# A change to a kernel

A Trainium2 kernel in Tile. Each change is traced through the code before it is run; then its result is given, and at the end why.

## The inputs

From the reference program:

~~~python
kernel_name = 'mk_xattn_ffn_d1_seqx_r4_fa3e8d'
~~~

The reference program's inputs, by name, type and shape:

~~~text
x: float32 [8, 256, 512]
fside_S2_0: float32 [256]
ctx_2048: float32 [8, 256, 512]
L0_xattn_k: float32 [32, 512]
L0_ffn_gate_w: float32 [8, 512]
L0_ffn_shared_wg: float32 [704, 512]
L0_ffn_shared_wu: float32 [704, 512]
L0_ffn_shared_wd: float32 [512, 704]
L0_ffn_exp_wg: float32 [8, 352, 512]
L0_ffn_exp_wu: float32 [8, 352, 512]
L0_ffn_exp_wd: float32 [8, 512, 352]
~~~

## The kernel

This version passes the check below.

~~~python
from contextlib import ExitStack
import concourse.bass as bass
import concourse.tile as tile
from concourse import mybir
from concourse.masks import make_identity
from concourse._compat import with_exitstack
F32 = mybir.dt.float32
I32 = mybir.dt.int32
AF = mybir.ActivationFunctionType
ALU = mybir.AluOpType
AX = mybir.AxisListType
PE = mybir.EngineType.PE
P = 128
B, D, L = 8, 256, 512
NH = 8
H = D // NH
NT = 16
R = D // NT
NTOK = NT * P
NLB = L // P
NCHUNK = 4
TPC = NT // NCHUNK
TC = TPC * P
NEXP = 8
FF = 352
F_TILES = [(0, 128), (128, 128), (256, 96)]
SFF = 2 * FF
NSF = 6
LAST = SFF % P
NGU = 2 * NLB * FF
NWD = len(F_TILES) * L
NBLK = 2 * NTOK // P + NEXP - 1
CPE = NTOK // P
NSURE = NBLK - 3
Q = 32
NQ = P // Q
HP = P // 2
SIN, SOUT = (0, 1, 0, 1), (0, 1, 1, 0)
BIN = (2, 3, 0, 1)
STRAIGHT, TURNED = (6, 7, 2, 3, 2, 5, 4), (4, 5, 3, 2)
TZ = [(d, d - 1) for d in STRAIGHT] + [(d - 1, d) for d in TURNED] + [(1, 0), (0, 1)]
NTZ = len(TZ) * HP
TZ_AT = {(0, 3): 0, (2, 3): 2, (0, 1): 3, (0, 2): 5, (1, 3): 7, (1, 2): 9}
TZ_10, TZ_01 = 11, 12
EPS = 1e-5
CTXBUFS, TZBUFS = 5, 3
WARM = 6
SCALE = 2.5
@with_exitstack
def tile_xattn_moe(
    ctx: ExitStack,
    tc: tile.TileContext,
    x: bass.AP,
    xv: bass.AP,
    cT: bass.AP,
    toep: bass.AP,
    skip: bass.AP,
    gwT: bass.AP,
    sgu: bass.AP,
    sd: bass.AP,
    egu: bass.AP,
    ed: bass.AP,
    out: bass.AP,
):
    nc = tc.nc
    V, G, A, T, S = nc.vector, nc.gpsimd, nc.scalar, nc.tensor, nc.sync
    ctx.enter_context(tc.manual_schedule())
    PS = bass.MemoryType.PSUM
    def pool(name, bufs=1, stack=ctx, **kw):
        return stack.enter_context(tc.tile_pool(name=name, bufs=bufs, **kw))
    shared_scope, conv_scope, ps_scope = ExitStack(), ExitStack(), ExitStack()
    const = pool("const")
    small = pool("small", 2)
    dram = pool("dram", space=bass.MemoryType.DRAM)
    rows = pool("rows", 4)
    shp = pool("shp", stack=shared_scope)
    cvp = pool("cvp", 3, stack=conv_scope, side="right")
    ps_acc = pool("ps_acc", 3, stack=ps_scope, space=PS)
    ps_tp = pool("ps_tp", 2, stack=ps_scope, space=PS)
    x1, x2, ctxT, tzs = {}, {}, {}, {}
    def load_tile(t):
        if t < NT:
            x1[t] = cvp.tile([P, L], F32, tag="x1", name=f"x1_{t}")
            S.dma_start(out=x1[t], in_=xv[t])
            ctxT[t] = cvp.tile([P, NLB + 2, B, R], F32, tag="ctx", name=f"ctxT_{t}", bufs=CTXBUFS)
            S.dma_start(out=ctxT[t], in_=cT[t])
    def load_residual(t):
        if 0 <= t < NT:
            x2[t] = shp.tile([P, L], F32, tag="x2", name=f"x2_{t}", bufs=9)
            S.dma_start(out=x2[t], in_=x[t])
    def load_toeplitz(h):
        if h < H:
            tzs[h] = cvp.tile([P, NTZ], F32, tag="tz", name=f"tz_{h}", bufs=TZBUFS)
            S.dma_start(out=tzs[h], in_=toep[h])
    load_tile(0)
    load_toeplitz(0)
    load_tile(1)
    load_toeplitz(1)
    ones = const.tile([P, P], F32, name="ones")
    G.memset(ones, 1.0)
    filler = rows.tile([P, 2 * P], F32, tag="xg", name="filler")
    G.memset(filler, 0.0)
    ident = const.tile([P, P], F32, name="ident")
    make_identity(nc, ident)
    skip_sb = const.tile([P, D], F32, name="skip_sb")
    S.dma_start(out=skip_sb, in_=skip.partition_broadcast(P))
    gw_sb = const.tile([P, NLB, 32], F32, name="gw_sb")
    G.memset(gw_sb, 0.0)
    S.dma_start(out=gw_sb[:, :, :NEXP], in_=gwT.rearrange("(k p) e -> p k e", p=P))
    load_tile(2)
    rank = const.tile([P, NEXP], F32, name="rank")
    base = const.tile([P, NEXP], F32, name="base")
    for e in range(NEXP):
        G.memset(rank[:, e : e + 1], float(NEXP - e))
        G.memset(base[:, e : e + 1], float(NTOK * e))
    upper = const.tile([P, P], F32, name="upper")
    G.memset(upper, 1.0)
    G.affine_select(
        out=upper,
        in_=upper,
        pattern=[[1, P]],
        compare_op=ALU.is_gt,
        fill=0.0,
        base=0,
        channel_multiplier=-1,
    )
    def iota(name, n, step, mult, base=0, dtype=F32):
        t = const.tile([P, n], dtype, name=name)
        G.iota(
            t,
            pattern=[[step, n]],
            base=base,
            channel_multiplier=mult,
            allow_small_or_imprecise_dtypes=True,
        )
        return t
    tokoff = iota("tokoff", NT, P, 1, base=-NTOK)
    lane = iota("lane", 1, 0, 1)
    blockno = iota("blockno", NBLK, 1, 0)
    thresh = iota("thresh", CPE, P, 0)
    quarter = const.tile([P, 1], F32, name="quarter")
    for q in range(NQ):
        G.memset(quarter[q * Q : (q + 1) * Q], float(q))
    place = const.tile([P, NEXP], F32, name="place")
    G.tensor_copy(place, base)
    xn_d = dram.tile([NTOK + P, L], F32, name="xn_d")
    xv_d = [dram.tile([P, L], F32, name=f"xv_d{t}") for t in range(NT)]
    NCOL = NEXP * CPE
    table = dram.tile([P * NCOL, 2], F32, name="table")
    zero = rows.tile([P, L], F32, tag="xg", name="zero")
    G.memset(zero, 0.0)
    S.dma_start(out=table.rearrange("(p c) f -> p (c f)", p=P), in_=zero[:, : 2 * NCOL])
    S.dma_start(out=xn_d[NTOK:, :], in_=zero)
    S.dma_start(out=out[NTOK:, :], in_=zero)
    entries = const.tile([P, NCHUNK, TPC, 2, 2], F32, name="entries")
    masks = []
    for n in range(2):
        G.tensor_copy(
            entries[:, :, :, n, 0], tokoff.rearrange("p (c i) -> p c i", c=NCHUNK)
        )
        masks.append(const.tile([P, 2 * TPC + 1, NEXP], F32, name=f"mask{n}"))
        G.memset(masks[n], 0.0)
    wsh = shp.tile([P, NLB, 2 * SFF], F32, name="wsh")
    wshd = shp.tile([P, NSF, L], F32, name="wshd")
    def load_shared():
        S.dma_start(out=wsh, in_=sgu)
        S.dma_start(
            out=wshd[:, : NSF - 1], in_=sd[: (NSF - 1) * P].rearrange("(t p) d -> p t d", p=P)
        )
        for half in range(2):
            S.dma_start(
                out=wshd[half * LAST : (half + 1) * LAST, NSF - 1], in_=sd[(NSF - 1) * P :]
            )
    def stats(mv, n, src):
        st = small.tile([P, V.BN_STATS_DIM], F32, tag="st", name=f"st{n}")
        V.bn_stats(st, src)
        V.bn_aggr(mv, st)
    eps = const.tile([P, 1], F32, name="eps")
    G.memset(eps, EPS)
    def root(n, var, scale):
        r = small.tile([P, 1], F32, tag="rstd", name=f"rstd{n}", bufs=3)
        A.activation(r, var, AF.Sqrt, scale=scale, bias=eps)
        return r
    def sums_of(src, scratch, n):
        mean = small.tile([P, 1], F32, tag="mean", name=f"mean{n}")
        var = small.tile([P, 1], F32, tag="var", name=f"var{n}")
        A.activation(scratch, src, AF.Identity, accum_out=mean)
        A.mul(mean, mean, -1.0 / L)
        A.activation(scratch, src, AF.Square, bias=mean, accum_out=var)
        return mean, root(n, var, 1.0 / L)
    def bias_of(n, mean, r):
        nb = small.tile([P, 1], F32, tag="nb", name=f"nb{n}", bufs=3)
        A.mul(nb, mean, r)
        return r, nb
    def rstd_of(mv, n):
        r = root(n, mv[:, 1:2], 1.0)
        V.reciprocal(r, r)
        nb = small.tile([P, 1], F32, tag="nb", name=f"nb{n}", bufs=3)
        V.scalar_tensor_tensor(nb, mv[:, 0:1], -1.0, r, ALU.mult, ALU.mult)
        return r, nb
    def normed(xn, src, rb):
        A.activation(xn, src, AF.Identity, scale=rb[0], bias=rb[1])
    def transposed(dst, src, n):
        pt = ps_tp.tile([P, NLB, P], F32, tag="tp", name=f"pt{n}")
        for k in range(NLB):
            T.transpose(pt[:, k, :], src[:, k * P : (k + 1) * P], ident)
        A.copy(dst, pt)
    vT, convT, xfT, xn1, xn2 = {}, {}, {}, {}, {}
    def make_vT(t):
        vT[t] = cvp.tile([P, NLB, B, R], F32, tag="vT", name=f"vT_{t}")
        transposed(vT[t].rearrange("p k b r -> p k (b r)"), xn1.pop(t), f"v_{t}")
    xq = {}
    def quarters(key, rows_d):
        xq[key] = cvp.tile([P, NQ, P], F32, tag="xq", name=f"xq_{key[0]}{key[1]}", bufs=3)
        for q in range(NQ):
            S.dma_start(
                out=xq[key][q * Q : (q + 1) * Q],
                in_=rows_d[:, q * P : (q + 1) * P].rearrange("(c b) m -> b c m", b=Q),
            )
    def squares_T(dst, key):
        V.transpose(
            dst.rearrange("p k (c b) -> p c k b", b=Q),
            xq.pop(key).rearrange("p c (k a) -> p c k a", a=Q),
        )
    ahead = {}
    def first_sums(t):
        if t >= NT:
            return
        xn1[t] = cvp.tile([P, NQ, NLB, Q], F32, tag="xn1", name=f"xn1_{t}", bufs=2)
        ahead[t] = sums_of(x1[t], xn1[t].rearrange("p s k a -> p (s k a)"), f"1_{t}")
    def first_norm(t):
        mean, r = ahead.pop(t)
        V.reciprocal(r, r)
        rb = bias_of(f"1_{t}", mean, r)
        xn = xn1.pop(t)
        normed(xn, x1.pop(t).rearrange("p (k s a) -> p s k a", s=NQ, a=Q), rb)
        A.dma_start(out=xv_d[t], in_=xn.rearrange("p s k a -> p (s k a)"))
    def square_vT(t):
        vT[t] = cvp.tile([P, NLB, B, R], F32, tag="vT", name=f"vT_{t}")
        squares_T(vT[t].rearrange("p k b r -> p k (b r)"), ("v", t))
    def second_norm(t, rb):
        xn = cvp.tile([P, L], F32, tag="xn2", name=f"xn2_{t}", bufs=2)
        normed(xn, x2[t], rb)
        A.dma_start(out=xn_d[t * P : (t + 1) * P, :], in_=xn)
        if t < NT - 1:
            return
        xn2[t] = cvp.tile([P, NLB, NQ, Q], F32, tag="xn1", name="xn2_kqa", bufs=2)
        A.copy(xn2[t], xn.rearrange("p (q k a) -> p k q a", q=NQ, a=Q))
    def xfT_of(t):
        c, i = divmod(t, TPC)
        if i == 0:
            xfT[c] = shp.tile([P, NLB, TPC, P], F32, tag="xfT", name=f"xfT_{c}", bufs=2)
        return xfT[c][:, :, i, :]
    def square_xfT(t):
        squares_T(xfT_of(t), ("f", t))
    def make_xfT(t):
        transposed(xfT_of(t), xn2.pop(t).rearrange("p k q a -> p (k q a)"), f"f_{t}")
    kvs = {}
    def head_cols(h):
        t, hh = divmod(h, 2)
        return t, slice(hh * NH, (hh + 1) * NH)
    def make_kv(h):
        if h >= H:
            return
        t, cols = head_cols(h)
        kv = cvp.tile([P, NLB, B, NH, NH], F32, tag="kv", name=f"kv_{h}")
        for mb in range(NLB):
            at = BIN.index(mb)
            G.tensor_tensor(
                kv[:, mb],
                vT[t][:, at, :, cols].unsqueeze(2).to_broadcast([P, B, NH, NH]),
                ctxT[t][:, at, :, cols].unsqueeze(3).to_broadcast([P, B, NH, NH]),
                ALU.mult,
            )
        kvs[h] = kv
    def conv_products(h):
        kv, tz = kvs.pop(h).rearrange("p k b j i -> p k (b j i)"), tzs.pop(h)
        pss = [
            ps_acc.tile([P, 2, B, NH, NH], F32, tag="acc", name=f"cv_{h}_{n}") for n in range(2)
        ]
        banks = [pss[lb // 2][:, lb % 2].rearrange("p b j i -> p (b j i)") for lb in range(NLB)]
        half = slice(0, HP), slice(HP, P)
        whole = slice(0, P)
        left = [[lb + 1] * 2 for lb in range(NLB)]
        def product(lb, mb, at, rows, cols):
            here = [n for n in range(2) if cols.start <= n * HP < cols.stop]
            first = left[lb][here[0]] == lb + 1
            for n in here:
                left[lb][n] -= 1
            T.matmul(
                banks[lb][cols],
                lhsT=tz[rows, at * HP : (at + len(here)) * HP],
                rhs=kv[rows, mb],
                start=first,
                stop=left[lb][here[0]] == 0,
            )
        def diagonal():
            for lb in range(NLB):
                product(lb, lb, TZ_01 if SIN[lb] else TZ_10, whole, half[1 - SOUT[lb]])
            for lb in range(NLB):
                product(lb, lb, TZ_10 if SIN[lb] else TZ_01, half[SIN[lb]], half[SOUT[lb]])
        if h == 0:
            order = [(0, 1), (0, 2), (0, 3), (1, 2), (1, 3), None, (2, 3)]
        else:
            order = [None, (0, 1), (0, 2), (1, 2), (0, 3), (1, 3), (2, 3)]
        for pair in order:
            if pair is None:
                diagonal()
            else:
                mb, lb = pair
                product(lb, mb, TZ_AT[pair], whole, whole)
        return pss
    def weigh(h, n, ps):
        t, cols = head_cols(h)
        if h % 2 == 0 and n == 0:
            convT[t] = cvp.tile([P, NLB, B, R], F32, tag="conv", name=f"convT_{t}")
        prod = cvp.tile([P, 2 * B, NH, NH], F32, tag="prod", name=f"prod_{h}_{n}", bufs=1)
        two = slice(2 * n, 2 * n + 2)
        V.tensor_tensor(
            prod,
            ps.rearrange("p k b j i -> p (k b) j i"),
            ctxT[t][:, 2 + 2 * n : 4 + 2 * n, :, cols]
            .rearrange("p k b i -> p (k b) i")
            .unsqueeze(2)
            .to_broadcast([P, 2 * B, NH, NH]),
            ALU.mult,
        )
        V.tensor_reduce(
            convT[t][:, two, :, cols].rearrange("p k b j -> p (k b) j"), prod, AX.X, ALU.add
        )
    skips, sums = {}, {}
    BY_HEAD = "p k b (h i) -> p (k b h) i"
    def skip_products(t):
        if t >= NT:
            return
        s = cvp.tile([P, NLB, B, R], F32, tag="skip", name=f"skip_{t}")
        G.tensor_tensor(s, vT[t], ctxT[t][:, :NLB], ALU.mult)
        flat = s.rearrange("p k b r -> p (k b) r")
        G.tensor_tensor(
            flat,
            flat,
            skip_sb[:, t * R : (t + 1) * R].unsqueeze(1).to_broadcast([P, NLB * B, R]),
            ALU.mult,
        )
        skips[t] = s
    def skip_sum(t):
        if t >= NT:
            return
        n = 2 * B * 2
        sums[t] = small.tile([P, 3 * n], F32, tag="w", name=f"w_{t}")
        V.tensor_reduce(
            sums[t][:, : 2 * n], skips[t].rearrange(BY_HEAD, i=NH), AX.X, ALU.add
        )
    def skip_turn(t):
        if t >= NT:
            return
        n = 2 * B * 2
        for half in range(2):
            A.copy(
                sums[t][half * HP : (half + 1) * HP, 2 * n :],
                sums[t][(1 - half) * HP : (2 - half) * HP, :n],
            )
    def skip_spread(t):
        if t >= NT:
            return
        G.tensor_tensor(
            skips[t].rearrange(BY_HEAD, i=NH),
            ctxT[t][:, 2:].rearrange(BY_HEAD, i=NH),
            sums.pop(t)[:, 2 * B * 2 :].unsqueeze(2).to_broadcast([P, NLB * B * 2, NH]),
            ALU.mult,
        )
    def add_skip(t):
        V.tensor_tensor(convT[t], convT[t], skips.pop(t), ALU.add)
    res = {}
    def residual_T(t):
        pt = ps_tp.tile([P, NLB, P], F32, tag="tp", name=f"ptr_{t}")
        for k in range(NLB):
            T.transpose(pt[:, k, :], convT[t][:, k].rearrange("p b r -> p (b r)"), ident)
        res[t] = pt
    def add_residual(t):
        V.tensor_tensor(x2[t], x2[t], res.pop(t).rearrange("p k l -> p (k l)"), ALU.add)
    lg, plT, picks = {}, {}, {}
    scatters = []
    def route_logits(c):
        pl = ps_tp.tile([P, TC], F32, tag="tp", name=f"pl_{c}")
        for k in range(NLB):
            T.matmul(
                pl[32 * k : 32 * (k + 1)],
                lhsT=gw_sb[:, k, :],
                rhs=xfT[c][:, k].rearrange("p i t -> p (i t)"),
                start=True,
                stop=True,
            )
        lg[c] = small.tile([P, TC], F32, tag="lg", name=f"lg_{c}")
        A.copy(lg[c], pl)
    def route_T(c):
        plT[c] = ps_tp.tile([P, TPC, P], F32, tag="tp", name=f"plT_{c}")
        for i in range(TPC):
            T.transpose(plT[c][:, i, :], lg[c][:, i * P : (i + 1) * P], ident)
    shape = [P, TPC, NEXP]
    def along(t):
        return t.unsqueeze(2).to_broadcast(shape)
    def route_scores(c):
        logit = small.tile(shape, F32, tag="logit", name=f"logit_{c}")
        V.tensor_reduce(
            logit,
            plT[c].rearrange("p i (k e) -> p i e k", k=NLB)[:, :, :NEXP, :],
            AX.X,
            ALU.add,
        )
        A.activation(plT[c][:, :, :NEXP], logit, AF.Sigmoid)
    def route_pick(c):
        def rt(name, s=shape, dtype=F32):
            return small.tile(s, dtype, tag=name, name=f"{name}_{c}")
        ps = plT.pop(c)
        def pt(n, m=NEXP):
            return ps[:, :, 32 * n : 32 * n + m]
        score, left, key = pt(0), pt(1), pt(2)
        best = rt("best", [P, TPC])
        top, sel = [], []
        for n in range(2):
            src = left if n else score
            top.append(rt(f"top{n}", [P, TPC]))
            sel.append(rt(f"sel{n}"))
            V.tensor_reduce(top[n], src, AX.X, ALU.max)
            V.tensor_tensor(key, src, along(top[n]), ALU.is_equal)
            V.tensor_tensor(key, key, rank.unsqueeze(1).to_broadcast(shape), ALU.mult)
            V.tensor_reduce(best, key, AX.X, ALU.max)
            V.tensor_tensor(sel[n], key, along(best), ALU.is_equal)
            if n == 0:
                V.scalar_tensor_tensor(left, sel[0], -2.0, score, ALU.mult, ALU.add)
        second, den = pt(3, 1)[:, :, 0], ps[:, :, 3 * 32 + 1]
        V.tensor_reduce(second, left, AX.X, ALU.max)
        V.tensor_tensor(den, top[0], second, ALU.add)
        V.tensor_scalar(den, den, 1e-20, 1.0 / SCALE, ALU.add, ALU.mult)
        V.reciprocal(den, den)
        entry = entries[:, c]
        for n in range(2):
            V.tensor_tensor(entry[:, :, n, 1], top[n], den, ALU.mult)
        mask = masks[c % 2]
        V.tensor_tensor(key, key, along(best), ALU.is_equal)
        V.tensor_tensor(mask[:, TPC : 2 * TPC], sel[0], key, ALU.add)
        picks[c] = (sel, entry, mask)
    ranks = {}
    def route_ranks(c):
        _, _, mask = picks[c]
        ps = ps_tp.tile([P, TPC + 1, NEXP], F32, tag="tp", name=f"rk_{c}")
        for n in range(TPC + 1):
            T.matmul(
                ps.rearrange("p i e -> p (i e)"),
                lhsT=ones if n else upper,
                rhs=mask[:, TPC - n : 2 * TPC + 1 - n].rearrange("p i e -> p (i e)"),
                start=(n == 0),
                stop=(n == TPC),
            )
        ranks[c] = ps
    def route_places(c):
        def rt(name, s=shape, dtype=F32):
            return small.tile(s, dtype, tag=name, name=f"{name}_{c}")
        sel, entry, _ = picks.pop(c)
        ps = ranks.pop(c)
        pos = ps[:, :TPC]
        V.tensor_tensor(pos, pos, place.unsqueeze(1).to_broadcast(shape), ALU.add)
        V.tensor_tensor(place, place, ps[:, TPC], ALU.add)
        for n in range(2):
            at, to = rt("at"), rt(f"to{n}", [P, TPC], I32)
            V.tensor_tensor(at, pos, sel[n], ALU.mult)
            with nc.allow_low_precision(reason="whole numbers below 2**14"):
                V.tensor_reduce(to, at, AX.X, ALU.add)
            for i in range(TPC):
                ins = G.indirect_dma_start(
                    out=table,
                    out_offset=bass.IndirectOffsetOnAxis(ap=to[:, i : i + 1], axis=0),
                    in_=entry[:, i, n, :],
                    in_offset=None,
                    bounds_check=P * NCOL - 1,
                    oob_is_err=True,
                )
                tc.declare_no_dep(ins.ins, group="table", reason="no two rows have one place")
                tc.add_to_no_dep_group("table", ins.ins)
                scatters.append(ins)
    hTs = {}
    owed = []
    def up_step(c, ft):
        if ft == 0:
            hTs[c] = shp.tile([P, NSF, TC], F32, tag="hT", name=f"hT_{c}")
        rhs = [xfT[c][:, k].rearrange("p i t -> p (i t)") for k in range(NLB)]
        pair = ps_acc.tile([P, 2, TC], F32, tag="acc", name=f"gu_{c}_{ft}")
        def product(n, m0, m):
            ps = pair[:, n]
            for k in range(NLB):
                T.matmul(
                    ps, lhsT=wsh[:, k, m0 : m0 + m], rhs=rhs[k], start=(k == 0), stop=(k == NLB - 1)
                )
            return ps
        if ft < NSF - 1:
            w = P
            g = product(0, ft * 2 * P, P)
            u = product(1, ft * 2 * P + P, P)
        else:
            w = LAST
            g = product(0, ft * 2 * P, 2 * w)
            u = g[w:]
        sg = shp.tile([P, TC], F32, tag="sg", name=f"sg_{c}_{ft}", bufs=2)
        A.activation(sg[:w], g[:w], AF.Sigmoid)
        def rest():
            V.tensor_tensor(sg[:w], sg[:w], g[:w], ALU.mult)
            if ft < NSF - 1:
                V.tensor_tensor(hTs[c][:, ft, :], sg, u, ALU.mult)
                return
            for half in range(2):
                V.tensor_tensor(
                    by_half(hTs[c][half * w : (half + 1) * w, ft], half),
                    by_half(sg[:w], half),
                    by_half(u, half),
                    ALU.mult,
                )
        owed.append(rest)
    def by_half(a, half):
        return a.rearrange("p (i h t) -> p i h t", h=2, t=P)[:, :, half]
    pair, both = [], []
    def down_step(c, i):
        t = c * TPC + i
        if i % 2 == 0:
            both.append(ps_acc.tile([P, 2, L], F32, tag="acc", name=f"dn_{t}"))
        ps = both[-1][:, i % 2]
        for ft in range(NSF - 1):
            T.matmul(
                ps,
                lhsT=hTs[c][:, ft, i * P : (i + 1) * P],
                rhs=wshd[:, ft, :],
                start=(ft == 0),
                stop=False,
            )
        pair.append((t, ps))
        if i % 2 == 0:
            return
        for half, (tt, pp) in enumerate(pair):
            at = slice(half * LAST, (half + 1) * LAST)
            j = tt - c * TPC
            T.matmul(
                pp,
                lhsT=hTs[c][at, NSF - 1, j * P : (j + 1) * P],
                rhs=wshd[at, NSF - 1, :],
                start=False,
                stop=True,
            )
        ready = pair[:]
        pair.clear()
        def rest():
            for tt, pp in ready:
                V.tensor_tensor(x2[tt], pp, x2[tt], ALU.add)
                S.dma_start(out=out[tt * P : (tt + 1) * P, :], in_=x2[tt])
        owed.append(rest)
    steps = []
    for c in range(NCHUNK):
        steps += [(8 * c + 10, up_step, c, ft) for ft in range(NSF)]
        steps += [(8 * c + 10, down_step, c, i) for i in range(TPC)]
    def settle():
        while owed:
            owed.pop(0)()
    def block_experts():
        def g(name, s, dtype=F32):
            return const.tile(s, dtype, name=name)
        V.tensor_tensor(place, place, base, ALU.subtract)
        full = g("full", [P, NEXP, CPE])
        V.tensor_tensor(
            full,
            place.unsqueeze(2).to_broadcast([P, NEXP, CPE]),
            thresh.unsqueeze(1).to_broadcast([P, NEXP, CPE]),
            ALU.is_gt,
        )
        nblk = g("nblk", [P, NEXP])
        V.tensor_reduce(nblk, full, AX.X, ALU.add)
        V.tensor_scalar_max(nblk, nblk, 1.0)
        ends = g("ends", [P, NEXP])
        V.tensor_copy(ends[:, 0:1], nblk[:, 0:1])
        for e in range(1, NEXP):
            V.tensor_tensor(ends[:, e : e + 1], ends[:, e - 1 : e], nblk[:, e : e + 1], ALU.add)
        gap = g("gap", [P, NEXP])
        V.tensor_scalar(gap, nblk, -1.0, float(CPE), ALU.mult, ALU.add)
        full_k = [P, NBLK, NEXP - 1]
        past = g("past", full_k)
        V.tensor_tensor(
            past,
            blockno.unsqueeze(2).to_broadcast(full_k),
            ends[:, : NEXP - 1].unsqueeze(1).to_broadcast(full_k),
            ALU.is_ge,
        )
        ek = g("ek", [P, NBLK], I32)
        with nc.allow_low_precision(reason="whole numbers below 8"):
            V.tensor_reduce(ek, past, AX.X, ALU.add)
        V.tensor_tensor(
            past, past, gap[:, : NEXP - 1].unsqueeze(1).to_broadcast(full_k), ALU.mult
        )
        col = g("col", [P, NBLK])
        V.tensor_reduce(col, past, AX.X, ALU.add)
        V.tensor_tensor(col, col, blockno, ALU.add)
        pick = g("pick", [P, NBLK])
        V.tensor_scalar(pick, col, lane, None, ALU.is_equal)
        used = g("used", [P, 1], I32)
        V.tensor_copy(used, ends[:, NEXP - 1 :])
        return ek, pick, used
    def load_table():
        tab = const.tile([P, P, 2], F32, name="tab")
        ins = S.dma_start(
            out=tab.rearrange("p b f -> p (b f)"),
            in_=table.rearrange("(p b) f -> p (b f)", b=P),
        )
        for s in scatters:
            tc.add_manual_dep(
                ins.ins,
                s.ins.name,
                mybir.DependencyInfo(mybir.DependencyClass.Sync, mybir.DependencyReason.DATA),
                reason="the table's rows come from all of them",
            )
        return tab
    def slots(tab, pick):
        def g(name, s, dtype=F32):
            return const.tile(s, dtype, name=name)
        by_quarter = g("by_quarter", [P, NQ, NQ, Q])
        V.tensor_copy(
            by_quarter,
            tab[:, :, 0]
            .rearrange("p (c b) -> p c b", b=Q)
            .unsqueeze(2)
            .to_broadcast([P, NQ, NQ, Q]),
        )
        ps = ps_tp.tile([P, 2 + NQ, NBLK], F32, tag="tp", name="slots_ps")
        for f in range(2):
            T.matmul(ps[:, f, :], lhsT=tab[:, :, f], rhs=pick, start=True, stop=True)
        for c in range(NQ):
            T.matmul(
                ps[:, 2 + c, :],
                lhsT=by_quarter[:, c].rearrange("p q b -> p (q b)"),
                rhs=pick,
                start=True,
                stop=True,
            )
        spare = g("spare", [P, NBLK])
        V.tensor_scalar(spare, ps[:, 0, :], 0.0, lane, ALU.is_equal, ALU.mult)
        row = g("row", [P, NBLK], I32)
        V.scalar_tensor_tensor(row, ps[:, 0, :], float(NTOK), spare, ALU.add, ALU.add)
        gate = g("gate", [P, NBLK])
        V.tensor_copy(gate, ps[:, 1, :])
        src = g("src", [P, NQ, NBLK], I32)
        for c in range(NQ):
            V.tensor_scalar_add(spare, ps[:, 2 + c, :], float(NTOK))
            V.tensor_scalar(src[:, c], spare, float(NQ), quarter, ALU.mult, ALU.add)
        return src, row, gate
    def first_of_all(t):
        mv = small.tile([P, V.BN_AGGR_DIM], F32, tag="mv", name=f"mvp_{t}")
        stats(mv, f"p_{t}", x1[t])
        xn1[t] = cvp.tile([P, L], F32, tag="xn1", name=f"xn1_{t}", bufs=2)
        normed(xn1[t], x1.pop(t), rstd_of(mv, f"p_{t}"))
    first_of_all(0)
    warm = ps_acc.tile([P, 2, L], F32, tag="acc", name="warm")[:, 0, : 2 * P]
    for _ in range(WARM):
        T.matmul(warm, lhsT=ones, rhs=filler, start=True, stop=True)
    make_vT(0)
    make_kv(0)
    first_of_all(1)
    skip_products(0)
    make_kv(1)
    todo = iter(steps)
    done = 0
    def step():
        nonlocal done
        _, f, *a = next(todo)
        f(*a)
        done += 1
    for h in range(H):
        t, odd = divmod(h, 2)
        load_toeplitz(h + 2)
        if not odd:
            load_tile(t + 3)
            load_residual(t - 1)
        elif t == NT - 1:
            load_residual(t)
        if h == 3:
            load_shared()
        if not odd:
            first_sums(t + 2)
        elif t + 2 < NT:
            first_norm(t + 2)
            quarters(("v", t + 2), xv_d[t + 2])
        c, r = divmod(h - 10, 8)
        if c >= 0 and r == 2:
            route_scores(c)
        settle()
        pss = conv_products(h)
        weigh(h, 0, pss[0])
        if odd and t > 0:
            add_residual(t - 1)
            mv = small.tile([P, V.BN_AGGR_DIM], F32, tag="mv", name=f"mv_{h}")
            stats(mv, f"2_{t}", x2[t - 1])
            rt = root(f"2_{t}", mv[:, 1:2], 1.0)
            V.reciprocal(rt, rt)
            nb = small.tile([P, 1], F32, tag="nb", name=f"nb2_{t}", bufs=3)
            V.tensor_scalar(nb, mv[:, 0:1], rt, -1.0, ALU.mult, ALU.mult)
            second_norm(t - 1, (rt, nb))
            quarters(("f", t - 1), xn_d[(t - 1) * P : t * P, :])
        if not odd and t > 0:
            add_skip(t - 1)
            if t + 1 < NT:
                square_vT(t + 1)
            if t > 1:
                square_xfT(t - 2)
        if c >= 0:
            if r == 2:
                route_pick(c)
            if r == 4:
                route_places(c)
        weigh(h, 1, pss[1])
        if odd or h == 0:
            skip_sum(t + odd)
            skip_turn(t + odd)
        if h == 0:
            make_vT(1)
        if not odd:
            skip_spread(t)
        make_kv(h + 2)
        if not odd:
            skip_products(t + 1)
        while done < min((h - 9) * 5 // 4, len(steps)) and steps[done][0] <= h:
            settle()
            step()
        if not odd and t > 0:
            residual_T(t - 1)
        if c >= 0:
            if r == 0:
                route_logits(c)
            if r == 1:
                route_T(c)
            if r == 3:
                route_ranks(c)
    last_t, last_c = NT - 1, NCHUNK - 1
    settle()
    add_skip(last_t)
    square_xfT(last_t - 1)
    step()
    residual_T(last_t)
    settle()
    add_residual(last_t)
    mv = small.tile([P, V.BN_AGGR_DIM], F32, tag="mv", name="mv_last")
    stats(mv, "2_last", x2[last_t])
    second_norm(last_t, rstd_of(mv, "_last"))
    step()
    make_xfT(last_t)
    conv_scope.close()
    wgu_pool = pool("wgu", side="right", reuse_waits="tile")
    wgu_sb = wgu_pool.tile([P, NEXP, NGU], F32, name="wgu_sb")
    for e in range(NEXP):
        S.dma_start(out=wgu_sb[:, e], in_=egu[e])
    step()
    assert done == len(steps) - NSF - TPC
    route_logits(last_c)
    settle()
    step()
    route_T(last_c)
    route_scores(last_c)
    route_pick(last_c)
    settle()
    step()
    route_ranks(last_c)
    route_places(last_c)
    ek, pick, used = block_experts()
    tab = load_table()
    settle()
    for _ in range(3):
        step()
        settle()
    src, row, gate = slots(tab, pick)
    step()
    settle()
    xn_q = xn_d.rearrange("t (q l) -> (t q) l", q=NQ)
    xgs, xTs, eks = {}, {}, {}
    def gather(k):
        if k >= NBLK:
            return
        xgs[k] = rows.tile([P, NQ, P], F32, tag="xg", name=f"xg_{k}")
        for c in range(NQ):
            G.indirect_dma_start(
                out=xgs[k][:, c, :],
                out_offset=None,
                in_=xn_q,
                in_offset=bass.IndirectOffsetOnAxis(ap=src[:, c, k : k + 1], axis=0),
                bounds_check=(NTOK + P) * NQ - 1,
                oob_is_err=True,
            )
    def load_ek(k):
        if k < NBLK:
            eks[k] = nc.values_load(
                ek[0:1, k : k + 1], engines=[PE], min_val=0, max_val=min(k, NEXP - 1),
                skip_runtime_bounds_check_because="a block's expert is a count of at most seven",
            )
    def block_T(k):
        if k >= NBLK:
            return
        xTs[k] = rows.tile([P, NLB, NQ, Q], F32, tag="xT", name=f"xT_{k}", bufs=3)
        V.transpose(
            xTs[k].rearrange("p k c b -> p c k b"),
            xgs.pop(k).rearrange("p c (k a) -> p c k a", a=Q),
        )
    AHEAD = 2
    for k in range(AHEAD + 2):
        gather(k)
    for k in range(AHEAD):
        load_ek(k)
    for k in range(TPC):
        step()
        settle()
        if k <= AHEAD:
            block_T(k)
    ps_scope.close()
    shared_scope.close()
    wd_pool = pool("wd", reuse_waits="tile")
    wd_sb = wd_pool.tile([P, NEXP, NWD], F32, name="wd_sb")
    for e in range(NEXP):
        wde = wd_sb[:, e].rearrange("p (t d) -> p t d", d=L)
        S.dma_start(
            out=wde[:, 0:2, :], in_=ed[e, 0 : 2 * P].rearrange("(t p) d -> p t d", p=P)
        )
        S.dma_start(out=wde[: FF - 2 * P, 2, :], in_=ed[e, 2 * P : FF])
    blk = pool("blk", 3, reuse_waits="tile")
    ps_b = pool("ps_b", 2, space=PS, reuse_waits="tile")
    NF = len(F_TILES)
    hs, hTb = {}, {}
    def block_up(k, last):
        n = min(k + 1, NEXP)
        ps = ps_b.tile([P, 2, L], F32, tag="up", name=f"up_{k}")
        wk = wgu_sb[:, :n].rearrange("p e f -> p (e f)")
        for m in range(2):
            for j in range(NLB):
                T.matmul(
                    ps[:, m, :FF],
                    lhsT=xTs[k][:, j].rearrange("p c b -> p (c b)"),
                    rhs=wk[:, bass.ds(eks[k] * NGU + (m * NLB + j) * FF, FF)],
                    start=(j == 0),
                    stop=(j == NLB - 1),
                )
        hk = blk.tile([P, FF], F32, tag="h", name=f"h_{k}")
        A.activation(hk, ps[:, 0, :FF], AF.Sigmoid)
        V.tensor_tensor(hk, hk, ps[:, 0, :FF], ALU.mult)
        xTs.pop(k)
        if not last:
            V.tensor_tensor(hk, hk, ps[:, 1, :FF], ALU.mult)
            hs[k] = hk
            return
        hp = blk.tile([P, NF, NQ, Q], F32, tag="hp", name=f"hp_{k}", bufs=1)
        for q0, q1, n in ((0, NQ - 1, NF), (NQ - 1, NQ, NF - 1)):
            squares = slice(q0 * NF * Q, (q0 * NF + (q1 - q0) * n) * Q)
            V.tensor_tensor(
                hp[:, :n, q0:q1].rearrange("p t q a -> p q t a"),
                hk[:, squares].rearrange("p (q t a) -> p q t a", t=n, a=Q),
                ps[:, 1, squares].rearrange("p (q t a) -> p q t a", t=n, a=Q),
                ALU.mult,
            )
        hs[k] = hp
    def last_hT(k):
        hp = hs.pop(k).rearrange("p t q a -> p (t q a)")
        pt = ps_b.tile([P, NF, P], F32, tag="dn", name=f"hT_ps_{k}")
        hT = blk.tile([P, NF, NQ, Q], F32, tag="hT", name=f"hTb_{k}")
        for ft, (f0, fw) in enumerate(F_TILES):
            T.transpose(pt[:fw, ft], hp[:, f0 : f0 + fw], ident)
        A.copy(hT[:, : NF - 1].rearrange("p t c b -> p t (c b)"), pt[:, : NF - 1])
        V.tensor_copy(hT[:fw, NF - 1].rearrange("p c b -> p (c b)"), pt[:fw, NF - 1])
        hTb[k] = hT
    def block_hT(k):
        hk = hs.pop(k)
        hT = blk.tile([P, NF, NQ, Q], F32, tag="hT", name=f"hTb_{k}")
        for c in range(NQ):
            for q in range(NQ):
                n = min(NF, FF // Q - q * NF)
                V.transpose(
                    hT[q * Q : (q + 1) * Q, :n, c],
                    hk[c * Q : (c + 1) * Q, q * NF * Q : (q * NF + n) * Q].rearrange(
                        "p (t a) -> p t a", a=Q
                    ),
                )
        hTb[k] = hT
    def block_down(k):
        n = min(k + 1, NEXP)
        ps = ps_b.tile([P, L], F32, tag="dn", name=f"y_{k}")
        wk = wd_sb[:, :n].rearrange("p e f -> p (e f)")
        hT = hTb.pop(k)
        for ft, (_, fw) in enumerate(F_TILES):
            T.matmul(
                ps,
                lhsT=hT[:fw, ft].rearrange("p c b -> p (c b)"),
                rhs=wk[:fw, bass.ds(eks[k] * NWD + ft * L, L)],
                start=(ft == 0),
                stop=(ft == NF - 1),
            )
        y = blk.tile([P, L], F32, tag="y", name=f"ys_{k}", bufs=3)
        A.activation(y, ps, AF.Copy, scale=gate[:, k : k + 1])
        G.indirect_dma_start(
            out=out,
            out_offset=bass.IndirectOffsetOnAxis(ap=row[:, k : k + 1], axis=0),
            in_=y,
            in_offset=None,
            bounds_check=NTOK + P - 1,
            oob_is_err=True,
            compute_op=ALU.add,
        )
    def blocks(first, end):
        for k in range(first, end):
            if k + AHEAD < end:
                load_ek(k + AHEAD)
                if k > first:
                    block_T(k + AHEAD)
            if k + AHEAD + 2 < end:
                gather(k + AHEAD + 2)
            if k < end - 1:
                block_up(k, False)
                block_hT(k)
                if k - 2 >= first:
                    block_down(k - 2)
            else:
                block_down(k - 2)
                block_up(k, True)
                block_down(k - 1)
                last_hT(k)
                block_down(k)
    more = nc.values_load(
        used[0:1, 0:1], min_val=NEXP, max_val=NBLK,
        skip_runtime_bounds_check_because="the rows fill at most so many blocks",
    )
    blocks(0, NSURE)
    with tc.If(more > NSURE):
        for k in range(NSURE, NBLK):
            gather(k)
        for k in range(NSURE, NBLK):
            block_T(k)
            if k < NSURE + AHEAD:
                load_ek(k)
        blocks(NSURE, NBLK)
def _orders():
    import numpy as np
    l = np.arange(L).reshape(NLB, 2, HP)
    ins = [l[mb, ::-1] if SIN[mb] else l[mb] for mb in BIN]
    outs = [l[lb, ::-1] if SOUT[lb] else l[lb] for lb in range(NLB)]
    return [np.concatenate(o).reshape(L) for o in (ins, outs)]
def _laid_out(a):
    import numpy as np
    def by_quarter(w):
        return w.reshape(NQ, NLB, Q, -1).transpose(1, 0, 2, 3).reshape(L, -1)
    _, outs = _orders()
    a = {n: v[..., outs] if v.shape[-1] == L and n != "L0_xattn_k" else v for n, v in a.items()}
    a["L0_ffn_shared_wd"], a["L0_ffn_exp_wd"] = (
        a["L0_ffn_shared_wd"][outs],
        a["L0_ffn_exp_wd"][:, outs],
    )
    ins = np.argsort(outs)[_orders()[0]]
    lag = np.arange(HP)[None, :] - np.arange(HP)[:, None]
    padded = np.concatenate([np.zeros((H, P), np.float32), a["L0_xattn_k"]], axis=1)
    toep = np.concatenate(
        [
            np.concatenate([padded[:, P + d * HP + lag] for d in above_below], axis=1)
            for above_below in TZ
        ],
        axis=2,
    )
    x = a["x"].reshape(B, NT, R, L).transpose(1, 0, 2, 3).reshape(NT, P, L)
    c = a["ctx_2048"].reshape(B, NT, R, L)
    c = np.concatenate([c[..., ins], c[..., 2 * P :]], axis=-1).reshape(B, NT, R, NLB + 2, P)
    g, u = a["L0_ffn_shared_wg"].T, a["L0_ffn_shared_wu"].T
    cols = [w[:, f : f + P] for f in range(0, SFF, P) for w in (g, u)]
    sgu = np.concatenate(cols, axis=1)
    sgu = by_quarter(sgu).reshape(NLB, P, 2 * SFF).transpose(1, 0, 2)
    gu = np.stack([a["L0_ffn_exp_wg"], a["L0_ffn_exp_wu"]], axis=1)
    gu = gu.reshape(NEXP, 2, FF, NQ, NLB, Q).transpose(0, 3, 5, 1, 4, 2)
    nf = len(F_TILES)
    squares = [q * nf + t for t in range(nf) for q in range(NQ) if q * nf + t < FF // Q]
    order = [s * Q + a for s in squares for a in range(Q)]
    return {
        "x": x,
        "xv": x[..., ins],
        "cT": c.transpose(1, 4, 3, 0, 2),
        "toep": toep,
        "skip": a["fside_S2_0"],
        "gwT": by_quarter(a["L0_ffn_gate_w"].T),
        "sgu": sgu,
        "sd": a["L0_ffn_shared_wd"].T,
        "egu": gu.reshape(NEXP, P, NGU),
        "ed": a["L0_ffn_exp_wd"].transpose(0, 2, 1)[:, order],
    }
def kernel(**inputs):
    import numpy as _np
    import concourse.bacc as _bacc
    from concourse.bass_utils import run_bass_kernel_spmd as _run
    given = _laid_out({n: _np.asarray(v) for n, v in inputs.items()})
    nc = _bacc.Bacc("TRN2", target_bir_lowering=False, num_devices=1)
    arrays, args = {}, []
    for name, a in given.items():
        a = _np.ascontiguousarray(a)
        arrays[f"in_{name}_dram"] = a
        args.append(
            nc.dram_tensor(
                f"in_{name}_dram", a.shape, mybir.dt.from_np(a.dtype), kind="ExternalInput"
            ).ap()
        )
    args.append(nc.dram_tensor("out_0_dram", (NTOK + P, L), F32, kind="ExternalOutput").ap())
    with tile.TileContext(nc) as tc:
        tile_xattn_moe(tc, *args)
    r = _run(nc, [arrays], core_ids=[0])
    o = r.results[0]["out_0_dram"][:NTOK, _np.argsort(_orders()[1])].reshape(NT, B, R, L)
    return _np.ascontiguousarray(o.transpose(1, 0, 2, 3)).reshape(B, D, L)
~~~

## The check

Each version is built for the chip and then run in the instruction-level simulator with its race detector on. The run must end, and the outputs must be finite and agree with the reference within bounds. A version can fail by a data race, a semaphore race, a deadlock, NaN or inf, wrong values, a read of memory that it has not written, or a refusal by the build. The simulator fills memory that was never written with NaN and refuses most reads of bytes that still belong to an earlier tile. Tile gives a tile its slot at its first write; tiles of one tag take their slots in the order in which the code first writes them, while other ready work may be reordered; a deadlock over slots is found when the kernel is built.

## Change 1, to the kernel above

~~~diff
--- before.py
+++ after.py
@@ -35,13 +35,14 @@
 Q = 32
 NQ = P // Q
 HP = P // 2
-SIN, SOUT = (0, 1, 0, 1), (0, 1, 1, 0)
-BIN = (2, 3, 0, 1)
-STRAIGHT, TURNED = (6, 7, 2, 3, 2, 5, 4), (4, 5, 3, 2)
+SIN, SOUT = (0, 0, 1, 1), (0, 1, 1, 0)
+BIN, BOUT = (1, 3, 0, 2), (0, 2, 1, 3)
+STRAIGHT, TURNED = (6, 7, 4, 5, 3, 2, 5, 4), (2, 3)
 TZ = [(d, d - 1) for d in STRAIGHT] + [(d - 1, d) for d in TURNED] + [(1, 0), (0, 1)]
 NTZ = len(TZ) * HP
-TZ_AT = {(0, 3): 0, (2, 3): 2, (0, 1): 3, (0, 2): 5, (1, 3): 7, (1, 2): 9}
-TZ_10, TZ_01 = 11, 12
+TZ_AT = {(0, 3): 0, (1, 3): 2, (0, 1): 4, (1, 2): 4, (0, 2): 6, (2, 3): 8}
+TZ_10, TZ_01 = 10, 11
+H9 = 10
 EPS = 1e-5
 CTXBUFS, TZBUFS = 5, 3
 WARM = 6
@@ -255,7 +256,7 @@
         squares_T(xfT_of(t), ("f", t))
     def make_xfT(t):
         transposed(xfT_of(t), xn2.pop(t).rearrange("p k q a -> p (k q a)"), f"f_{t}")
-    kvs = {}
+    kvs, kss, boths = {}, {}, {}
     def head_cols(h):
         t, hh = divmod(h, 2)
         return t, slice(hh * NH, (hh + 1) * NH)
@@ -273,47 +274,80 @@
                 ALU.mult,
             )
         kvs[h] = kv
+        if h >= H9:
+            ks = rows.tile([P, L], F32, tag="xg", name=f"ks_{h}")
+            flat = kv.rearrange("p k b j i -> p k (b j i)")
+            G.tensor_tensor(ks, flat[:, 0], flat[:, 1], ALU.add)
+            td = cvp.tile([P, 2, P], F32, tag="td", name=f"td_{h}", bufs=2)
+            tb = tzs[h][:, : 4 * P].rearrange("p (n m q) -> p n m q", n=2, m=2)
+            G.tensor_tensor(td, tb[:, :, 0], tb[:, :, 1], ALU.subtract)
+            kss[h] = ks, td
     def conv_products(h):
         kv, tz = kvs.pop(h).rearrange("p k b j i -> p k (b j i)"), tzs.pop(h)
         pss = [
             ps_acc.tile([P, 2, B, NH, NH], F32, tag="acc", name=f"cv_{h}_{n}") for n in range(2)
         ]
-        banks = [pss[lb // 2][:, lb % 2].rearrange("p b j i -> p (b j i)") for lb in range(NLB)]
+        places = [BOUT.index(lb) for lb in range(NLB)]
+        banks = [pss[n // 2][:, n % 2].rearrange("p b j i -> p (b j i)") for n in places]
         half = slice(0, HP), slice(HP, P)
         whole = slice(0, P)
-        left = [[lb + 1] * 2 for lb in range(NLB)]
-        def product(lb, mb, at, rows, cols):
+        total = [1, 2, 3, 3 if h >= H9 else 4]
+        left = [[n] * 2 for n in total]
+        def product(lb, w, x, cols=whole):
             here = [n for n in range(2) if cols.start <= n * HP < cols.stop]
-            first = left[lb][here[0]] == lb + 1
+            first = left[lb][here[0]] == total[lb]
             for n in here:
                 left[lb][n] -= 1
             T.matmul(
                 banks[lb][cols],
-                lhsT=tz[rows, at * HP : (at + len(here)) * HP],
-                rhs=kv[rows, mb],
+                lhsT=w,
+                rhs=x,
                 start=first,
                 stop=left[lb][here[0]] == 0,
             )
+        def of(at, n=2, rows=whole):
+            return tz[rows, at * HP : (at + n) * HP]
         def diagonal():
             for lb in range(NLB):
-                product(lb, lb, TZ_01 if SIN[lb] else TZ_10, whole, half[1 - SOUT[lb]])
+                product(lb, of(TZ_01 if SIN[lb] else TZ_10, 1), kv[:, lb], half[1 - SOUT[lb]])
             for lb in range(NLB):
-                product(lb, lb, TZ_10 if SIN[lb] else TZ_01, half[SIN[lb]], half[SOUT[lb]])
+                rows = half[SIN[lb]]
+                at = TZ_10 if SIN[lb] else TZ_01
+                product(lb, of(at, 1, rows), kv[rows, lb], half[SOUT[lb]])
         if h == 0:
             order = [(0, 1), (0, 2), (0, 3), (1, 2), (1, 3), None, (2, 3)]
+        elif h < H9:
+            order = [None, (0, 2), (1, 2), (0, 1), (0, 3), (1, 3), (2, 3)]
         else:
-            order = [None, (0, 1), (0, 2), (1, 2), (0, 3), (1, 3), (2, 3)]
+            order = [None, (0, 1), (2, 3)]
         for pair in order:
             if pair is None:
                 diagonal()
             else:
                 mb, lb = pair
-                product(lb, mb, TZ_AT[pair], whole, whole)
+                product(lb, of(TZ_AT[pair]), kv[:, mb])
+        if h >= H9:
+            ks, td = kss.pop(h)
+            same = ps_acc.tile([P, 2, L], F32, tag="acc", name=f"same_{h}")[:, 0]
+            T.matmul(same, lhsT=of(TZ_AT[0, 2]), rhs=ks, start=True, stop=True)
+            again, turned = [
+                rows.tile([P, L], F32, tag="xg", name=f"{name}_{h}") for name in ("same", "turned")
+            ]
+            A.copy(again, same)
+            for n in range(2):
+                A.copy(turned[half[n]], same[half[1 - n]])
+            boths[h] = {2: again, 3: turned}
+            product(2, td[:, 1], kv[:, 1])
+            product(3, td[:, 0], kv[:, 0])
         return pss
     def weigh(h, n, ps):
         t, cols = head_cols(h)
         if h % 2 == 0 and n == 0:
             convT[t] = cvp.tile([P, NLB, B, R], F32, tag="conv", name=f"convT_{t}")
+        for i, lb in enumerate(BOUT[2 * n : 2 * n + 2]):
+            if lb in boths.get(h, ()):
+                bank = ps[:, i].rearrange("p b j i -> p (b j i)")
+                V.tensor_tensor(bank, bank, boths[h].pop(lb), ALU.add)
         prod = cvp.tile([P, 2 * B, NH, NH], F32, tag="prod", name=f"prod_{h}_{n}", bufs=1)
         two = slice(2 * n, 2 * n + 2)
         V.tensor_tensor(
@@ -939,7 +973,7 @@
     import numpy as np
     l = np.arange(L).reshape(NLB, 2, HP)
     ins = [l[mb, ::-1] if SIN[mb] else l[mb] for mb in BIN]
-    outs = [l[lb, ::-1] if SOUT[lb] else l[lb] for lb in range(NLB)]
+    outs = [l[lb, ::-1] if SOUT[lb] else l[lb] for lb in BOUT]
     return [np.concatenate(o).reshape(L) for o in (ins, outs)]
 def _laid_out(a):
     import numpy as np
~~~

### Trace

1. Hunks in order.
   - Constants: new `SIN`, `BIN`, `BOUT`, `STRAIGHT`, `TURNED` and `TZ_AT`; `NTZ` goes from 13·64 to 12·64; `H9 = 10`.
   - New dicts `kss` and `boths`.
   - `make_kv`, for h ≥ 10: `ks` (pool `rows`, tag `xg`) and `td` (pool `cvp`, tag `td`, 2 bufs), both written by GpSimd.
   - `conv_products`: banks are placed through `BOUT`, and `total` replaces the counts. For h ≥ 10 the order is shorter, with one more `acc` PSUM tile `same_h`, two ScalarE-written `xg` tiles, and products on `td`.
   - `weigh`: adds `boths` onto a PSUM bank.
   - `_orders`: outputs are taken in `BOUT` order.

2. Does `TZ_AT` match the tables? For D = 2(lb−mb), `SIN` 0 needs STRAIGHT and `SIN` 1 needs TURNED, with columns (D, D+1) for `SOUT` 0 and (D+1, D) for `SOUT` 1.
   - (0,3): 6,7 at 0.
   - (1,3): 4,5 at 2.
   - (0,1) and (1,2): 3,2 at 4.
   - (0,2): 5,4 at 6.
   - (2,3): turned 2,3 at 8.
   - The list has 8+2+2 = 12 entries, so (1,0) is 10 and (0,1) is 11.
   All agree.

3. Do the layouts agree? `weigh` reads `ctxT` places 2..5 as output places 0..3. Input places 2,3 are blocks 0 (`SIN` 0) and 2 (`SIN` 1); `BOUT[0:2]` is 0,2 with `SOUT` 0,1, which is equal. `skip_turn` makes output places 2,3 out of input places 0,1 with halves swapped. Those are blocks 1,3 with `SIN` 0,1 against `SOUT` 1,0, which are swapped as required. `make_kv` uses `BIN.index(mb)` and the banks use `BOUT.index(lb)`. `_laid_out` and the final argsort both take `_orders()`, so the layout holds.

4. Is the algebra for h ≥ 10 right? T02 has columns 5,4 and T13 has 4,5, so one is the other with column halves exchanged. `same` = T02(kv0+kv1). The view `tb` of the first 512 columns gives td[0] = T03−T13 and td[1] = T12−T02. Then lb2 = same + td[1]·kv1 = T02·kv0 + T12·kv1, and lb3 = turned + td[0]·kv0 = T13·kv1 + T03·kv0. Both are the needed sums.

5. Do the start and stop counts close? lb3 has the diagonal, (2,3) and td, which is 3. lb2 has the diagonal and td, which is 2, yet `total[2]` is 3. Its start still falls on the diagonal's first write of each half (left is 3), but `stop` is never true there. The Trainium skill's PSUM page says that on hardware `last_mm` behaves as 0x0 and a synchronised mid-group read is allowed, so on a chip the values stand.

6. SBUF space, in bytes per partition with tiles rounded up to 32:
   - const 10816, small 6656, rows 14336;
   - shp 18432+22528+12288+16384+12288+4096 = 86016;
   - cvp before 92928, now −768+2048, so 94208.
   The total is 212032. The SBUF page gives about 208 KiB usable, leaving about 800, so it fits narrowly. The later pools (`wgu` 90112, `wd` 49152, `blk` 16512) come to less.

7. Do the `xg` slots (4) suffice? The first-write order is ks10, ks11, again10, turned10, ks12, again11, turned11, ks13. At `turned_h` the most that is live is ks_h, ks_{h+1}, again_h and turned_h, which is 4. `ks_{h+2}` can take the slot of `ks_h`, already read by the `same_h` matmul, or that of an older `turned`. `again11` in ks11's slot comes after the matmul that reads ks11. No cycle arises here.

8. Operand legality: GpSimd touches only SBUF in `ks` and `td`. ScalarE reads PSUM with fp32 output. VectorE's `V.tensor_tensor(bank, bank, boths[h].pop(lb), ALU.add)` has one PSUM input. `tzs[h+2]` is requested by `load_toeplitz(h + 2)` at the head's start, before `make_kv(h + 2)`. Nothing unwritten is read.

9. Do the `acc` slots suffice? `ps_acc` has 3 bufs of two banks (6 banks), and `ps_tp` holds the other 2. For h ≥ 10 `conv_products` first writes cv_h_0 and cv_h_1 (the diagonal touches both), then `same_h`, which makes three. Neither cv tile can be freed before `same_h`: lb2 in cv_h_0 and lb3 in cv_h_1 get their td products after it, and `weigh` needs `again` and `turned`. So all three slots must be free of anyone else. At h = 10 no step has run, and cv_9 tiles are freed by `weigh(9, ...)`. From h = 11 to 15 an `up_step` tile is read by its `rest()`, and `settle()` runs that before `conv_products`. Those heads pass.

10. Can a `down_step` tile be open at that moment? `both.append(ps_acc.tile(...))` happens at even i, and `rest` is appended only at odd i; even i returns with nothing in `owed`. The schedule is `done < min((h - 9) * 5 // 4, ...)`:
    - h = 10: 1
    - h = 11: 2
    - h = 12: 3
    - h = 13: 5
    - h = 14: 6
    - h = 15: 30//4 = 7
    - h = 16: 35//4 = 8
    Index 6 is `down_step(0, 0)`, run at the end of h = 15. Index 7, `down_step(0, 1)`, runs in h = 16 after `conv_products(16)`.

11. Trace of h = 16: dn_0 holds slot one. `settle()` finds nothing that frees it, since `pair` still contains it. cv_16_0 and cv_16_1 take slots two and three. `same_16` needs a fourth. dn_0 is released only after the closing matmuls of `down_step(0, 1)` and its VectorE `rest`, written after `same_16` on the TensorE stream. cv_16_0 and cv_16_1 wait on matmuls and copies that come behind `same_16`. Could `down_step(0, 1)` be pulled ahead? The kernel enters `tc.manual_schedule()`, whose body is not printed; its name suggests that the written order is kept. Before the change, dn_0 plus two cv tiles was exactly three, which closed.

12. Weighing: mathematics, layout, `xg` and SBUF space hold, and on a chip the missing stop is harmless to the values. The PSUM slot cycle at head 16 does not depend on timing if TensorE work stays in written order. It would be found while slots are assigned, before any value exists. The forecast is a deadlock over the `acc` slots, found at build.

Verdict before the run: it deadlocks (chance of passing: 8 in 100).

### Result

The version deadlocked.

~~~text
DeadlockException: Deadlock detected!
Tile same_16_1423 (needed by I-1424, InstMatmult from kernel.py::332) is waiting for a slot of tag 'acc' of pool 'ps_acc' (bufs=3); all of that tag's slots are held by cv_16_0_1411, cv_16_1_1412, dn_0_1389.
Tile tz_19_1470 (needed by I-1471, InstDMACopy from kernel.py::95) is waiting for a slot of tag 'tz' of pool 'cvp' (bufs=3); all of that tag's slots are held by tz_16_1203, tz_17_1314, tz_18_1395.
If the tiles on a line above must be live at the same time, raise bufs= for their tag or give some of them another tag.
  line 1038, in kernel: with tile.TileContext(nc) as tc:
~~~

## Trying a fix

Step 11 found it: `same_16` waits while dn_0, cv_16_0 and cv_16_1 hold all three `acc` slots. `tz_19` only follows, behind tz_16. A one-bank product fits tag `tp`, where at most one of two slots is then held. Step 5's `total[2]` is corrected too.

~~~diff
--- before.py
+++ after.py
@@ -292,5 +292,5 @@
         half = slice(0, HP), slice(HP, P)
         whole = slice(0, P)
-        total = [1, 2, 3, 3 if h >= H9 else 4]
+        total = [1, 2, 2, 3] if h >= H9 else [1, 2, 3, 4]
         left = [[n] * 2 for n in total]
         def product(lb, w, x, cols=whole):
@@ -329,5 +329,5 @@
         if h >= H9:
             ks, td = kss.pop(h)
-            same = ps_acc.tile([P, 2, L], F32, tag="acc", name=f"same_{h}")[:, 0]
+            same = ps_tp.tile([P, L], F32, tag="tp", name=f"same_{h}")
             T.matmul(same, lhsT=of(TZ_AT[0, 2]), rhs=ks, start=True, stop=True)
             again, turned = [
~~~

The `acc` demand returns to two `cv` tiles beside one `dn` tile. In `tp`, odd heads hold only the residual tile, and even heads at most `plT` or `rk`, so `same_h` has the second slot until its copies end. PSUM stays at 8 banks. The remaining risks are the about 800 bytes of SBUF margin and a value or race fault in later heads that the build failure hid. Chance of passing: 82 in 100.

The patched version passed the check.

The run confirms that the build completes and the simulated values agree; the patched version was not run on a chip. The patch cures the fault. `same_h` now shares two `tp` slots with the transposes and routing tiles. Writing both `down_step` calls of a pair between the same two heads is another place to mend. The `total` hunk was not tested alone.

## Why change 1 failed

The deciding rule, from the code and the message, is that tiles which must be live together cannot outnumber their tag's `bufs`, and a half-finished pair counts among them. Before the change a head opened only two `acc` tiles, so an open down tile beside them filled the tag exactly and could wait for its closing step in the same head.

On a chip. The build stops while the instructions are being ordered, so no program exists and nothing reaches a chip.

The trace in hindsight. Steps 9 to 11 decided it, and they hold. Recounting gives the pace 1, 2, 3, 5, 6, 7, 8 for heads 10 to 16 and the 212032 bytes of SBUF, as written. Step 11 leaned on the name `tc.manual_schedule()`, whose body is left out; the message settles that the closing step did not rescue the order. The missing stop of step 5 is real: `total[2]` was 3 for two products from head 10 on. The patched version has 2 there. The pass supports the layout, algebra and space steps, whose lines the patch leaves alone.

To carry over. When a change adds a PSUM tile inside a loop body, count that tag's live slots at its first write, including a tile left half finished by an interleaved step of an earlier trip whose closing step is written later.
